# A change to a kernel

A Trainium2 kernel in raw Bass. Each change is traced through the code before it is run; then its result is given, and at the end why.

## The inputs

The reference program's inputs, by name, type and shape:

~~~text
x: float32 [3125, 128]
src: int32 [53125]
dst: int32 [53125]
edge_attr_4: float32 [53125, 4]
edge_type_64: int32 [53125]
L0_gnn_W_w: float32 [128, 128]
L0_gnn_W_b: float32 [128]
L0_gnn_a_w: float32 [4, 64]
L0_gnn_a_b: float32 [4]
L1_gnn_W: float32 [128, 128]
L2_gnn_agg_W: float32 [128, 128]
L2_gnn_agg_b: float32 [128]
L2_gnn_edge_W1: float32 [4, 128]
L2_gnn_edge_b1: float32 [128]
L2_gnn_edge_W2: float32 [128, 1]
L2_gnn_edge_b2: float32 [1]
L2_gnn_upd_W1: float32 [256, 128]
L2_gnn_upd_b1: float32 [128]
L2_gnn_upd_W2: float32 [128, 128]
L2_gnn_upd_b2: float32 [128]
L2_gnn_ln_g: float32 [128]
L2_gnn_ln_b: float32 [128]
L2_gnn_res_W: float32 [128, 128]
L3_gnn_W_self: float32 [128, 128]
L3_gnn_b_self: float32 [128]
L3_gnn_W_msg: float32 [128, 128]
L3_gnn_b_msg: float32 [128]
L3_gnn_rel_emb: float32 [64, 128]
~~~

## The kernel

This version passes the check below. Parts that the changes do not touch are left out, as marked.

~~~python
import concourse.bass as bass
from concourse import mybir
from contextlib import ExitStack
fp32 = mybir.dt.float32
bf16 = mybir.dt.bfloat16
fp32r = mybir.dt.float32r
i32 = mybir.dt.int32
ALU = mybir.AluOpType
ACT = mybir.ActivationFunctionType
AX = mybir.AxisListType.X
P = 128
F = 128
# ... lines 13 to 15 left out
ROW0 = F + H
KW = F + 2 * H
KB = 3
# ... lines 19 to 24 stand in the diff
NREL = 64
BIG = 1.0e30
PAD_DST = 1000000
# ... lines 28 to 31 left out
RBUF = 2
OBUF = 3
ABUF = 6
XBUF = 4
ACH = 5
CBUF = 6
RG = 3
RANK0 = 4096.0
def gnn_kernel(nc, ins, out):
    N = ins["x"].shape[0]
    E = ins["src"].shape[0]
    NB = -(-N // P)
    LASTR = N - (NB - 1) * P
    NN = NB * P
# ... lines 46 to 51 left out
    JN = NB + 1
    NT = NB * JN
    HT = JN // 2
    HW = HT * P
    NU = 2 * NB
    NBATCH = -(-NT // BT)
    BANKS = -(-NB // 4)
# ... lines 59 to 79 left out
    def blocks(i):
        return range(4 * i, min(4 * i + 4, NB))
    def nodes(i):
        return slice(blocks(i)[0], blocks(i)[-1] + 1)
# ... lines 84 to 87 left out
    def width(i):
        return len(blocks(i)) * P
# ... lines 90 to 98 left out
        q = [q for q in range(BANKS) if b in even(q)][0]
        return 4 * q + b - even(q)[0]
    def even_need(i):
# ... lines 102 to 107 stand in the diff
        return range(RG * g, min(RG * g + RG, NB))
    def kgroup(i):
        return range(KB * i, min(KB * i + KB, NB))
    tab = [nc.dram_tensor("tab0", (NN, ROW0), fp32, kind="Internal").ap()]
    tab += [nc.dram_tensor(f"tab{n}", (NN, F), fp32, kind="Internal").ap() for n in (1, 2, 3)]
    ndt = nc.dram_tensor("ndt", (NN, 2 * H), fp32, kind="Internal").ap()
    rows_d = nc.dram_tensor("rows_d", (2, NT * P), bf16, kind="Internal").ap()
    adj_d = nc.dram_tensor("adj_d", (BANKS, P, NB, 4 * P), bf16, kind="Internal").ap()
    crel_d = nc.dram_tensor("crel_d", (BANKS, NREL, 4 * P), fp32, kind="Internal").ap()
    rc_d = nc.dram_tensor("rc_d", (1, NN), fp32, kind="Internal").ap()
    ctx = ExitStack()
    with ctx:
        def sb(name, shape, dt=fp32):
            return ctx.enter_context(nc.sbuf_tensor(name, shape, dt))
        def sem(name):
            return ctx.enter_context(nc.semaphore(name))
# ... lines 124 to 135 left out
        ring = sb("ring", [P, 16640], bf16)
        big = sb("big", [P, 12928])
        X = sb("X", [P, NB, F])
        XT = sb("XT", [P, NN])
        T0 = sb("T0", [P, NB, ROW0])
        bias3 = T0[:, :, 0:F]
        T1_0, RC_0, AG_0, NX_0, BIG_W = 0, 3200, 6400, 9728, 12928
        T1f = big[:, T1_0:T1_0 + NN]
        T1 = T1f.rearrange("p (b f) -> p b f", f=F)
# ... lines 145 to 148 left out
        NX = big[:, NX_0:NX_0 + NN].rearrange("p (b f) -> p b f", f=F)
# ... lines 150 to 174 left out
        OH = ring[:, 0:2 * RG * OHW].rearrange("p (r i c j) -> p r i c j", r=2, i=RG, c=CW)
        CG = CW // 4
        PAIRS = ring[:, 3120:3120 + RG * OHW // 2].rearrange("p (g s j) -> p g s j", s=2, j=JN)
        QUADS = ring[:, 4000:4000 + 2 * RG * CG * JN].rearrange("p (r i g j) -> p r i g j", r=2, i=RG, g=CG)
        Wp = ring[:, 6240:6240 + 2 * PAYS * NBC].rearrange("p (b w c k t) -> p b w c k t", w=2, c=CW, k=3, t=2)
        sb2 = ring[:, 14240:14240 + 2 * RG * CW].rearrange("p (m t) -> p m t", t=2)
        LO = ring[:, 0:2 * P * CW].rearrange("p (r n c) -> p r n c", r=2, c=CW)
        Wk = ring[:, 12240:12240 + 2 * NBC].rearrange("p (b k c) -> p b k c", k=2, c=CW)
        sbm = ring[:, 13240:13240 + NBC].rearrange("p (b c) -> p b c", c=CW)
# ... lines 184 to 189 stand in the diff
        adjf = adjf_r[:, :].rearrange("p (r n) -> p r n", r=XBUF)
        identr = identr_r[:, :]
        crel = ring[:, 9472:9472 + 4 * 4 * P].bitcast(fp32).rearrange("p (r n) -> p r n", r=2)
        crelT = ring[:, 11520:11520 + 4 * CT].bitcast(fp32).rearrange("p (r n) -> p r n", r=2)
        adj3 = ring[:, 0:3 * ACH * 4 * P].rearrange("p (r k n) -> p r k n", r=3, k=ACH)
        crel3 = ring[:, 7680:7680 + 4 * 4 * P].bitcast(fp32).rearrange("p (r n) -> p r n", r=2)
        vo = sb("vo", [P, 3 * BT * (VW + P)])
        vals = vo[:, 0:3 * BT * VW].rearrange("p (r t k) -> p r t k", r=3, t=BT)
        ohd = vo[:, 3 * BT * VW:3 * BT * (VW + P)].rearrange("p (r t k) -> p r t k", r=3, t=BT)
# ... lines 199 to 219 left out
        SLr = sb("SLr", [P, 2, NT], bf16)
        SLd = vo[:, 1700:1700 + JN * BP].bitcast(bf16).rearrange("p (j b t) -> p j b t", j=JN, t=2)
        EWS = sb("EWS", [P, NT])
# ... lines 223 to 233 left out
        iota = sb("iota", [P, P])
# ... lines 235 to 288 left out
        S = sb("S", [4, U, P])
# ... lines 290 to 297 left out
        bself = sb("bself", [P, F])
        bmsg = sb("bmsg", [P, F])
# ... lines 300 to 327 left out
        cnt = sb("cnt", [P, NB])
        rc = sb("rc", [P, NB])
        PS = ctx.enter_context(nc.psum_tensor("PS", [P, 4096], fp32))
        def bank(i):
            return PS[:, 512 * i:512 * (i + 1)]
# ... lines 333 to 396 left out
        row_in = [[sem(f"row_in{k}_{r}") for r in range(RBUF)] for k in range(2)]
        hots_src = sem("hots_src")
        hots_dst = sem("hots_dst")
        gathered_up = sem("gathered_up")
        scattered = sem("scattered")
# ... lines 402 to 404 left out
        vals_ready = sem("vals_ready")
        sums_cp = sem("sums_cp")
        hots_wide = sem("hots_wide")
        cnt_ready = sem("cnt_ready")
# ... lines 409 to 423 left out
        ohs_ready = sem("ohs_ready")
        adj_mm = sem("adj_mm")
        rel_mm = sem("rel_mm")
# ... lines 427 to 439 stand in the diff
        mm2_add = sem("mm2_add")
        silu2 = sem("silu2")
        xr = sem("xr")
# ... lines 443 to 445 left out
        up1 = sem("up1")
        up1_sum = sem("up1_sum")
        up1_act = sem("up1_act")
# ... lines 449 to 456 stand in the diff
        g_tab = sem("g_tab")
        passed = sem("passed")
        g_max = sem("g_max")
# ... lines 460 to 477 left out
        def norm_wait(eng, n, piece=2):
            eng.wait_ge(norm_act, 3 * n - 2 + piece)
            if piece:
                eng.wait_ge(norm_dve, 2 * n - 2 + piece)
        def general_of(eng):
            eng.wait_ge(gen_ready, 1)
            return eng.value_load(gen_i[0:1, 0:1], min_val=0, max_val=1)
# ... lines 485 to 487 left out
            return 2 + NCH * (gen_own(L) + 2 * NB) + (L >= 2)
        def gen_past(L):
# ... lines 490 to 495 stand in the diff
            acts = sum(1 for n in range(s + 1) if on_act(n))
            if acts:
                eng.wait_ge(wide_act, acts)
            if s + 1 - acts:
                eng.wait_ge(wide_dve, s + 1 - acts)
        def chunk_of(s):
            return s // NB * NCK + s % NB // ACH
        def chunk(n):
# ... lines 504 to 510 stand in the diff
        @block.sync
        def _(sp):
# ... lines 513 to 530 left out
            sp.dma_start(X[:, 0:HNB, :], ins["x"][0:HNB * P, :].rearrange("(b p) f -> p b f", p=P)).then_inc(x_in, 16)
            sp.dma_start(X[:, HNB:NB - 1, :], ins["x"][HNB * P:(NB - 1) * P, :].rearrange("(b p) f -> p b f", p=P)).then_inc(x_in, 16)
            sp.dma_start(X[0:LASTR, NB - 1, :], ins["x"][(NB - 1) * P:N, :]).then_inc(x_in, 16)
# ... lines 534 to 546 left out
            def row_load(k, h, sem_, to=rows):
                sp.dma_start(to[:, k, h % RBUF, :], rows_d[k:k + 1, h * HW:(h + 1) * HW].to_broadcast([P, HW])).then_inc(sem_[h % RBUF], 16)
# ... lines 549 to 565 left out
            for h in range(RBUF, NU):
                if h >= 2 * RBUF:
                    sp.wait_ge(hots_src, 2 * (h - RBUF + 1))
                row_load(0, h, row_in[0])
                row_load(1, h, row_in[1])
            general = general_of(sp)
            with sp.If(general == 1):
                sp.dma_start(tab[0].rearrange("(b p) f -> p b f", p=P), T0[:, :, :]).then_inc(g_tab, 16)
                sp.wait_ge(g_nodes, 1)
                sp.dma_start(ndt.rearrange("(b p) f -> p b f", p=P), nodeE).then_inc(g_tab, 16)
# ... lines 576 to 578 left out
            sp.dma_start(rcB, rc_d.to_broadcast([P, NN])).then_inc(rc_out, 16)
            for q in range(BANKS):
                w = even_width(q)
# ... lines 582 to 606 stand in the diff
                    n = q * NCK + i
                    c0, c1 = i * ACH, min(i * ACH + ACH, NB)
                    if n == 3:
                        norm_wait(sp, 3)
# ... lines 611 to 620 stand in the diff
            for piece, (b0_, b1_) in enumerate(PIECES):
                norm_wait(sp, 5, piece)
                b1_ = min(b1_, NB - 1)
                sp.dma_start(out[b0_ * P:b1_ * P, :].rearrange("(b p) f -> p b f", p=P), X[:, b0_:b1_, :]).then_inc(out_done, 16)
            sp.dma_start(out[(NB - 1) * P:N, :], X[0:LASTR, NB - 1, :]).then_inc(out_done, 16)
            sp.wait_ge(out_done, 16 * 4)
        @block.gpsimd
        def _(pool):
            G = nc.gpsimd
            G.iota(iota_i[:, :], pattern=[[1, P]], base=0, channel_multiplier=0).then_inc(iotas, 1)
            G.iota(m16_i[:, :], pattern=[[0, P // 16], [1, 16]], base=0, channel_multiplier=0).then_inc(iotas, 1)
            G.iota(pcol_i[:, :], pattern=[[0, 1]], base=0, channel_multiplier=1).then_inc(iotas, 1)
            G.iota(thr_i[:, :], pattern=[[P, NB]], base=0, channel_multiplier=0).then_inc(iotas, 1)
            pool.wait_ge(consts, 1)
            G.memset(attr[MAIN:P, :], 0.0).then_inc(pool_consts, 1)
            pool.wait_ge(pool_consts, 1)
            G.memset(zeros[:, :], 0.0).then_inc(pool_consts, 1)
            G.memset(onesb[:, :], 1.0).then_inc(pool_consts, 1)
            G.memset(SLc[:, :, :, :], 0.0).then_inc(pool_consts, 1)
            G.memset(attrS[:, :, ATT:ATW], 1.0).then_inc(pool_consts, 1)
            pool.wait_ge(iotas, 4)
            G.tensor_copy(IJ[:, :], iota_i[:, 1:JN + 1]).then_inc(pool_consts, 1)
            G.tensor_copy(IB, iota_i[:, 1:NB + 1].unsqueeze(2).to_broadcast([P, NB, CW])).then_inc(pool_consts, 1)
            pool.wait_ge(base_ready, 1)
            pool.wait_ge(fields_ready, 1)
            for b in range(NB):
                at = pool.value_load(cbi[0:1, b:b + 1], min_val=0, max_val=NCH - CW)
                G.tensor_copy(Wk[:, b, :, :], comb[:, 0:2, bass.ds(at, CW)])
                G.tensor_copy(Wp[:, b, 0, :, :, :], comb[:, 2:5, bass.ds(at, CW)].rearrange("p k c -> p c k").unsqueeze(3).to_broadcast([P, CW, 3, 2])).then_inc(win_cp, 1)
            pool.wait_ge(attr_tr, 4)
            G.tensor_copy(IN, iota_i[:, :].unsqueeze(2).to_broadcast([P, P, CW])).then_inc(pool_consts, 1)
            for h in range(2):
                cs = slice(16 * HALF[h][0], 16 * (HALF[h][-1] + 1))
                pool.wait_ge(ew_act, 3 * h + 2)
                G.tensor_tensor(ewr[:, cs], EW[:, cs], ewp[:, 0, cs], ALU.subtract).then_inc(ew_sub, 1)
                pool.wait_ge(ew_act, 3 * h + 3)
                pool.wait_ge(ew_sub, 2 * h + 1)
                G.tensor_tensor(ewp[:, 2, cs], ewr[:, cs], ewp[:, 1, cs], ALU.subtract).then_inc(ew_sub, 1)
                pool.wait_ge(ew_sub, 2 * h + 2)
                for b in (range(0, EARLY), range(EARLY, NB))[h]:
                    at = pool.value_load(cbi[0:1, b:b + 1], min_val=0, max_val=NCH - CW)
                    G.tensor_copy(Wp[:, b, 1, :, :, :], ewp[:, :, bass.ds(at, CW)].rearrange("p k c -> p c k").unsqueeze(3).to_broadcast([P, CW, 3, 2])).then_inc(win_ew, 1)
            pool.wait_ge(place_done, NB)
            G.memset(vals[:, :, :, ROW0:VW], 1.0).then_inc(ones_col, 1)
            general = general_of(pool)
            def sums_gather(L):
                wide = ROW0 if L == 0 else F
                kind, ago = min(L, 1), max(L - 1, 0) * NCH
                with pool.Fori(0, NCH) as c:
                    pool.wait_ge(g_idxs[kind], c + (ago + 1))
                    pool.sem_inc(passed, 1)
                    G.indirect_dma_start(g_row[:, 0:wide], None, tab[L],
                                         bass.IndirectOffsetOnAxis(ap=g_idx[:, 0:1], axis=0)).then_inc(g_got[kind], 16)
                    if L == 0:
                        G.indirect_dma_start(g_nd, None, ndt,
                                             bass.IndirectOffsetOnAxis(ap=g_dix[:, 0:1], axis=0)).then_inc(g_got[kind], 16)
                    if L == 3:
                        G.indirect_dma_start(g_rel, None, ins["rel_emb"],
                                             bass.IndirectOffsetOnAxis(ap=g_dix[:, 0:1], axis=0)).then_inc(g_got[kind], 16)
            with pool.If(general == 1):
                pool.wait_ge(g_tab, 16)
                with pool.Fori(0, NCH) as c:
                    pool.wait_ge(g_max_i, c + 1)
                    pool.sem_inc(passed, 1)
                    G.indirect_dma_start(g_row, None, tab[0],
                                         bass.IndirectOffsetOnAxis(ap=g_idx[:, 0:1], axis=0)).then_inc(g_max_got, 16)
                pool.wait_ge(g_tab, 32)
# ... lines 688 to 690 left out
                pool.wait_ge(g_self, 1)
                G.tensor_tensor(NX.rearrange("p b (h f) -> p b h f", h=H), T0[:, :, 0:F].rearrange("p b (h f) -> p b h f", h=H),
                                wself[:, :, :].unsqueeze(3).to_broadcast([P, NB, H, FH]), ALU.mult).then_inc(g_self, 1)
# ... lines 694 to 717 stand in the diff
        def turn_steps(n):
            return [m for m in (2 * (n - REST), 2 * (n - REST) + 1) if 0 <= m < BANKS]
        def key_steps(n):
# ... lines 721 to 735 left out
        def xt_wait(eng, n, i):
            if i < HBANK:
                eng.wait_ge(xt_dve, (n - 1) * HBANK + i + 1)
            else:
                eng.wait_ge(xt_act, (n - 1) * (BANKS - HBANK) + i - HBANK + 1)
        @block.scalar
        def _(act):
# ... lines 743 to 840 left out
            def slots_twice(some):
# ... lines 842 to 844 left out
                C.copy(SLr2[:, ts, :], SLr[:, 1, ts].unsqueeze(2).to_broadcast([P, n, 2])).then_inc(pairs_ready, 1)
            def hots_widened(k, turn):
                n = len(batch(k))
                act.wait_ge(hots_dst, turn * NBATCH + k + 1)
                if k >= 3:
                    act.wait_ge(scattered, turn * NT + batch_end(k - 3))
# ... lines 851 to 888 left out
            def sums_copy(b):
                act.wait_ge(scattered, (b + 1) * JN)
                C.copy(SUMS[:, b, :], bank(6 + b % 2)[:, 0:VW]).then_inc(sums_cp, 1)
            for k in range(NBATCH):
                n = len(batch(k))
                act.wait_ge(z_ready, k + 1)
                if k >= 3:
                    act.wait_ge(scattered, batch_end(k - 3))
                C.activation(vals[:, k % 3, 0:n, F:ROW0], lz[:, k % 2, 0:n, :], ACT.Exp, bias=negc[:, 0:1]).then_inc(w_ready, 1)
# ... lines 898 to 906 left out
            general = general_of(act)
# ... lines 908 to 913 left out
            def deviations(n, h):
                s = slice(*((0, HNB), (HNB, NB))[h])
                act.wait_ge(var_ready, 2 * n - 1 + h)
                C.activation(rstd[:, s], mb[:, s], ACT.Sqrt, bias=eps[:, 0:1], scale=1.0 / F).then_inc(std_ready, 1)
# ... lines 918 to 931 left out
            def split(n, src, ready):
                for i in range(BANKS + 1):
                    if i < BANKS:
                        ready(i)
                        C.copy(XP[:, nodes(i), 0, :], src[:, nodes(i), :]).then_inc(xp_top, 1)
                    if i:
                        act.wait_ge(xp_rest, BANKS * n + i)
                        C.copy(XP[:, nodes(i - 1), 1, :], AG[:, cols(i - 1)].rearrange("p (b f) -> p b f", f=F)).then_inc(xp_mid, 1)
            C.copy(SLd, SLc[:, 1, :, :].unsqueeze(3).to_broadcast([P, JN, BP, 2])).then_inc(pairs_ready, 1)
            def round_rows(n, i):
                norm_wait(act, n, piece_of(i))
                C.copy(XH[:, nodes(i), :], X[:, nodes(i), :]).then_inc(xp_top, 1)
# ... lines 944 to 946 left out
            scaled_rows(X, range(0, QNB))
            for i in range(QBANK):
                round_rows(1, i)
            scaled_rows(X, range(QNB, HNB - 4))
# ... lines 951 to 953 left out
            scaled_rows(X, ACT2)
            act.wait_ge(rc_tr, 1)
            C.copy(crow[:, :], bank(7)[0:NB, 0:P]).then_inc(rc_cp, 1)
            def rel_rows(q):
# ... lines 958 to 964 stand in the diff
                for b in range(NB):
                    s = q * NB + b
                    act.wait_ge(adj_mm, s + 1)
                    if s >= XBUF:
# ... lines 969 to 975 stand in the diff
                    if q and b == 4:
                        rel_rows(q - 1)
                act.wait_ge(rel_mm, (q + 1) * NB)
                C.copy(crelT[:, q % 2, 0:w // 2], bank(5 + q % 2)[:, 0:w // 2]).then_inc(crelT_cp, 1)
            rel_rows(BANKS - 1)
            normalise(2, X)
            copy_xt(1)
            for i in range(BANKS):
# ... lines 984 to 999 stand in the diff
            normalise(3, T1)
            normalise(4, X)
# ... lines 1002 to 1004 left out
            for s in range(BANKS * NB):
                if on_act(s):
                    to, raw = to_widen(act, s)
                    C.copy(to, raw).then_inc(wide_act, 1)
            normalise(5, X)
        @block.vector
        def _(dve):
            done = [0]
            V = nc.vector
            def link(instr):
                done[0] += 1
                instr.then_inc(dve_order, 1)
                dve.wait_ge(dve_order, done[0])
            def loose(instr):
                done[0] += 1
                instr.then_inc(dve_order, 1)
                return done[0]
# ... lines 1022 to 1026 left out
            V.memset(X[:, NB - 1, :], 0.0).then_inc(padded, 1)
# ... lines 1028 to 1036 left out
            V.tensor_scalar(edge_f[0:NG, 2, :], edge_f[0:NG, 2, :], 0.0, float(NREL - 1), ALU.max, ALU.min).then_inc(edge_cast, 1)
# ... lines 1038 to 1066 left out
            V.tensor_scalar(comb[:, 4, :], TY[:, :], -float(NREL), None, ALU.add).then_inc(fields_ready, 1)
# ... lines 1068 to 1150 left out
            link(V.tensor_scalar(ov[:, :, :], rank[:, :, :], float(P), None, ALU.is_ge))
            loose(V.scalar_tensor_tensor(lo[:, :, :], ov[:, :, :], -float(P), rank[:, :, :], ALU.mult, ALU.add))
            link(V.tensor_tensor(dg[:, :, :], sbm, IB, ALU.is_equal))
            link(V.scalar_tensor_tensor(jr[:, :, :], dg[:, :, :], float(JN), sbm, ALU.mult, ALU.subtract))
            link(V.tensor_tensor(jr[:, :, :], jr[:, :, :], ov[:, :, :], ALU.mult))
            link(V.tensor_tensor(jr2[:, :, :, :].rearrange("p b c t -> p (b c) t"),
                                 jr[:, :, :].rearrange("p b c -> p (b c)").unsqueeze(2).to_broadcast([P, NBC, 2]),
                                 sbm.rearrange("p b c -> p (b c)").unsqueeze(2).to_broadcast([P, NBC, 2]), ALU.add))
            def slot_weights(b):
                dve.wait_ge(slots_cp, b + 1)
                v = bank(5 + b % 2)[:, 3 * JN:6 * JN].rearrange("p (k j) -> p j k", k=3)
                V.tensor_reduce(EWS[:, b * JN:(b + 1) * JN], v, AX, ALU.add).then_inc(ews_done, 1)
# ... lines 1163 to 1169 stand in the diff
                n = len(batch(k))
                if k >= 3:
                    dve.wait_ge(hots_wide, turn * NBATCH + k - 2)
                t = batch(k)
                dve.wait_ge(pairs_ready, 4 if turn else 1 + (t[-1] >= (NB - 1) * JN))
                V.tensor_tensor(ohb[:, k % 3, 0:n, :].rearrange("p t (h d) -> p t h d", d=2),
                                iotab[:, :].rearrange("p (h d) -> p h d", d=2).unsqueeze(1).to_broadcast([P, n, P // 2, 2]),
                                SLr2[:, t[0]:t[-1] + 1, :].unsqueeze(2).to_broadcast([P, n, P // 2, 2]), ALU.is_equal).then_inc(hots_dst, 1)
            def first_need(h):
                return max(0, (HT * h) // BT - 4)
# ... lines 1180 to 1236 left out
            def gathered(k, c0, c1):
                n = len(batch(k))
                a = -(-n // 3)
                v = PS[:, (k % 3) * 1024:(k % 3) * 1024 + 512 * a].rearrange("p (a m) -> p a m", a=a)
                return v[:, :, 0:GW * min(n, 3)].rearrange("p a (i m) -> p a i m", m=GW)[:, :, :, c0:c1]
# ... lines 1242 to 1261 left out
            def own_group(i, step):
                if step == 0:
                    dve.wait_ge(sums_cp, blocks(i)[-1] + 1)
# ... lines 1265 to 1267 left out
            for k in range(NBATCH):
                n = len(batch(k))
                a = -(-n // 3)
                dve.wait_ge(gathered_up, batch_end(k))
                zk = z[:, k % 2, 0:n, :].rearrange("p (a i) h -> p a i h", a=a)
                V.tensor_reduce(zk, gathered(k, F, F + 4 * H).rearrange("p a i (t h) -> p a i h t", t=4), AX, ALU.add).then_inc(z_step, 1)
# ... lines 1274 to 1283 left out
                V.tensor_tensor(va[:, :, :, 0:F].rearrange("p a i (h f) -> p a i h f", h=H),
                                gathered(k, 0, F).rearrange("p a i (h f) -> p a i h f", h=H),
                                va[:, :, :, F:ROW0].unsqueeze(4).to_broadcast([P, a, n // a, H, FH]), ALU.mult).then_inc(vals_ready, 1)
# ... lines 1287 to 1292 left out
            def sums(L):
                kind, K, past = min(L, 1), gen_own(L), gen_past(L)
# ... lines 1295 to 1306 left out
                dve.wait_ge(g_step[kind], past + 2)
                with dve.Fori(0, NCH) as c:
                    m = dve.snap(c * (K + 2 * NB))
                    if L == 0:
                        V.tensor_scalar(g_dcl, SD[:, 1, bass.ds(c, 1)], float(N - 1), None, ALU.min).then_inc(g_step[kind], 1)
# ... lines 1312 to 1343 left out
            general = general_of(dve)
# ... lines 1345 to 1383 left out
            V.reciprocal(rc[:, :], rc[:, :]).then_inc(cnt_ready, 1)
# ... lines 1385 to 1404 left out
            def normalise(dst, *steps):
# ... lines 1406 to 1420 left out
                def scale(h):
# ... lines 1422 to 1442 left out
            def split(n, src):
                def low(i):
                    dve.wait_ge(xp_mid, BANKS * (n - 1) + i + 1)
                    V.tensor_tensor(XP[:, nodes(i), 2, :], AG[:, cols(i)].rearrange("p (b f) -> p b f", f=F), XP[:, nodes(i), 1, :], ALU.subtract).then_inc(xp_low, 1)
                for i in range(BANKS):
                    dve.wait_ge(xp_top, BANKS * n + i + 1)
                    V.tensor_tensor(AG[:, cols(i)].rearrange("p (b f) -> p b f", f=F), src[:, nodes(i), :], XP[:, nodes(i), 0, :], ALU.subtract).then_inc(xp_rest, 1)
# ... lines 1450 to 1452 left out
            def set_hots(q, j, buf):
# ... lines 1454 to 1460 left out
                V.tensor_tensor(buf[:, 2 * OH1:2 * OH1 + CT].rearrange("p (n b) -> p n b", b=4), IN1[:, P - NREL:P, :],
                                d[:, 2, :].unsqueeze(1).to_broadcast([P, NREL, 4]), ALU.is_equal).then_inc(ohs_ready, 1)
# ... lines 1463 to 1468 left out
            for q in range(BANKS):
                if q >= 2:
                    dve.wait_ge(rel_mm, (q - 1) * NB)
                if q:
                    set_hots(q, NB, ohx[:, q % 2, :])
                for b in range(NB):
                    s = q * NB + b
                    if s >= 3:
                        dve.wait_ge(rel_mm, s - 2)
                    set_hots(q, b, ohs[:, s % 3, :])
                    if q == 0:
                        for i in range(BANKS):
                            if b == min(1 + i, NB - 1):
                                dve.wait_ge(xp_top, i + 1)
                                V.tensor_tensor(XL[:, nodes(i), :], X[:, nodes(i), :], XH[:, nodes(i), :].bitcast(fp32), ALU.subtract).then_inc(xp_rest, 1)
# ... lines 1484 to 1493 left out
            for i in range(BANKS):
                dve.wait_ge(mm2, i + 1)
                V.tensor_tensor(NX[:, nodes(i), :], psum4(i), bagg[:, :].unsqueeze(1).to_broadcast([P, len(blocks(i)), F]), ALU.add).then_inc(mm2_add, 1)
            split(1, T1)
            for i in range(BANKS):
                dve.wait_ge(silu2, i + 1)
                dve.wait_ge(xr, i + 1)
                V.tensor_tensor(NX[:, nodes(i), :], psum4(i), bu2[:, :].unsqueeze(1).to_broadcast([P, len(blocks(i)), F]), ALU.add).then_inc(xr_add, 1)
            loose(V.tensor_tensor(X[:, :, :], X[:, :, :], lnb[:, :].unsqueeze(1).to_broadcast([P, NB, F]), ALU.add))
            def sums_out2(q):
                dve.wait_ge(scattered, NT + JN * (blocks(q)[-1] + 1))
# ... lines 1505 to 1507 left out
            def sums_at(k):
                return [q for q in range(BANKS) if k == (JN * (blocks(q)[-1] + 1) - 1) // BT + 3]
# ... lines 1510 to 1512 left out
            for k in range(NBATCH):
                n = len(batch(k))
                a = -(-n // 3)
                if k:
                    for h in units_at(k):
# ... lines 1518 to 1527 stand in the diff
                if (JN * (blocks(q)[-1] + 1) - 1) // BT + 3 >= NBATCH:
                    sums_out2(q)
            with dve.If(general == 1):
# ... lines 1531 to 1538 left out
            def add_update(i):
                dve.wait_ge(up2, i + 1)
                return loose(V.tensor_tensor(NX[:, nodes(i), :], psum4(i), NX[:, nodes(i), :], ALU.add))
            for i in range(2):
                hidden_sum(i)
            normalise(T1, hidden_ahead, add_update, stats)
            def add_xb(i):
                dve.wait_ge(g_done, i + 1)
                return loose(V.tensor_tensor(NX[:, nodes(i), :], T1[:, nodes(i), :], X[:, nodes(i), :], ALU.add))
            normalise(X, add_xb, stats)
            for i in range(BANKS):
# ... lines 1550 to 1556 stand in the diff
                V.tensor_tensor(NX[:, nodes(i), :], psum4(i), bias3[:, nodes(i), :], ALU.add).then_inc(xr_add, 1)
            def sums_out3(q):
                dve.wait_ge(acc, BANKS + q + 1)
                V.tensor_tensor(AG[:, even_cols(q)], bank(6 + q % 2)[:, 0:even_width(q)], rcB[:, even_cols(q)], ALU.mult).then_inc(ag_ready, 1)
            for s in range(BANKS * NB):
                if not on_act(s):
                    to, raw = to_widen(dve, s)
# ... lines 1564 to 1570 stand in the diff
            settle()
            with dve.If(general == 1):
                sums(3)
            def add_message(i):
                dve.wait_ge(post, BANKS + i + 1)
                return loose(V.tensor_tensor(NX[:, nodes(i), :], psum4(i), NX[:, nodes(i), :], ALU.add))
            normalise(X, add_message, stats)
        @block.tensor
        def _(pe):
# ... lines 1580 to 1627 left out
            def rank_sums(b):
# ... lines 1629 to 1632 left out
                to = bank(5 + b % 3)
# ... lines 1634 to 1687 left out
            def slot_rows(q):
                n = len(blocks(q)) * JN
                pe.wait_ge(slots_cp, blocks(q)[-1] + 1)
# ... lines 1691 to 1695 left out
            def keys(i):
# ... lines 1697 to 1701 left out
                for k, b in enumerate(kgroup(i)):
                    to = bank(i % 4)[:, k * KW:(k + 1) * KW]
# ... lines 1704 to 1753 left out
            def spot(k, i):
                return (k % 3) * 1024 + 512 * (i // 3) + GW * (i % 3)
            def gather0(k):
                if k >= 3:
                    pe.wait_ge(vals_ready, k - 2)
                for i, t in enumerate(batch(k)):
                    h, l = t // HT, t % HT
                    pe.wait_ge(hots_src, 2 * h + 2)
                    to = spot(k, i)
# ... lines 1763 to 1793 left out
            def sums(L):
                kind, K, past = min(L, 1), gen_own(L), gen_past(L)
# ... lines 1796 to 1802 left out
                with pe.Fori(0, NCH) as c, pe.Fori(0, NB) as w:
                    m = pe.snap(c * (K + 2 * NB) + w * 2)
                    pe.wait_ge(g_step[kind], m + (past + K + 3))
# ... lines 1806 to 1809 left out
                pe.wait_ge(g_step[kind], past + gen_total(L))
            general = general_of(pe)
# ... lines 1812 to 1820 left out
            pe.wait_ge(cnt_ready, 1)
            T.transpose(bank(7)[0:NB, 0:P], rc[:, :], ident[:, :]).then_inc(rc_tr, 1)
            def build(s):
                q, b = s // NB, s % NB
                if b == 0:
                    pe.wait_ge(ohs_ready, q * JN + 2)
# ... lines 1827 to 1830 left out
                pe.wait_ge(ohs_ready, q * JN + b + 2)
# ... lines 1832 to 1850 left out
                o.then_inc(rel_mm, 1)
# ... lines 1852 to 1859 left out
            def apply1(s):
# ... lines 1861 to 1867 left out
                to = bank(3 + q % 2)
# ... lines 1869 to 1916 left out
                pe.wait_ge(xr_add, i + 1)
                T.matmul(PS[:, cols(i)], Wu1[:, 0, :], XT[:, cols(i)], start=True, stop=True).then_inc(upx, 1)
            pe.wait_ge(upx_cp, BANKS)
# ... lines 1920 to 1931 stand in the diff
                    o.then_inc(gathered_up, 1)
# ... lines 1933 to 1938 stand in the diff
                    if j == 0 and b % 4 == 0 and q >= 2:
                        pe.wait_ge(ag_ready, 1 * BANKS + q - 1)
                    T.matmul(bank(6 + q % 2)[:, (b % 4) * P:(b % 4 + 1) * P], vals[:, k % 3, i, 0:F], ohd[:, k % 3, i, :],
                             start=j == 0, stop=j == JN - 1).then_inc(scattered, 1)
            gather2(0)
            gather2(1)
            for k in range(NBATCH):
                if k + 2 < NBATCH:
                    gather2(k + 2)
                scatter2(k)
            with pe.If(general == 1):
# ... lines 1950 to 1966 left out
            for q in range(BANKS):
                w = even_width(q)
                to = bank(6 + q % 2)
                if q >= 2:
                    pe.wait_ge(ag_ready, 2 * BANKS + q - 1)
                for b in range(NB):
                    s = q * NB + b
                    widened(pe, s)
# ... lines 1975 to 1981 stand in the diff
            dense(post, lambda i: pe.wait_ge(ag_ready, 2 * BANKS + (even_need(i) if i < 6 else BANKS)), [(AG, WmT[:, :])])
_INS = {'x': 'x', 'src': 'src', 'dst': 'dst', 'attr': 'edge_attr_4', 'typ': 'edge_type_64',
        'W_w': 'L0_gnn_W_w', 'W_b': 'L0_gnn_W_b', 'a_w': 'L0_gnn_a_w', 'a_b': 'L0_gnn_a_b', 'W1': 'L1_gnn_W',
# ... lines 1985 to 2004 left out
~~~

## The check

Each version is built for the chip and then run in the instruction-level simulator with its race detector on. The run must end, and the outputs must be finite and agree with the reference within bounds. A version can fail by a data race, a semaphore race, a deadlock, NaN or inf, wrong values, a read of memory that it has not written, or a refusal by the build. The simulator fills memory that was never written with NaN and refuses most reads of bytes that still belong to an earlier tile.

## Change 1, to the kernel above

~~~diff
--- before.py
+++ after.py
@@ -19,6 +19,8 @@
 VW = ROW0 + 1
 GW = 160
 BT = 6
+FAR = 2
+GBUF = 4
 ATT = 96
 ATK = ATT + 3
 ATW = ATK + 1
@@ -102,6 +104,16 @@
         return 1 + [q for q in range(BANKS) if blocks(i)[-1] in even(q)][0]
     def batch(k):
         return range(BT * k, min(BT * k + BT, NT))
+    def near(k):
+        return batch(k)[:BT - FAR] if len(batch(k)) == BT else batch(k)
+    def far(k):
+        return batch(k)[len(near(k)):]
+    def near_until(t):
+        return sum(1 for k in range(NBATCH) for n in near(k) if n < t)
+    def far_batches(k):
+        return sum(1 for n in range(k + 1) if len(far(n)))
+    def far_uses(k):
+        return sum(1 for n in range(k % 3, k + 1, 3) if len(far(n)))
     def source(t):
         return t % JN if t % JN < NB else t // JN
     def trio(g):
@@ -184,6 +196,8 @@
         IB = ring[:, 13740:13740 + NBC].rearrange("p (b c) -> p b c", c=CW)
         OH1 = 128 * 4
         CT = NREL * 4
+        far_row = ring[:, RBUF * HW:RBUF * HW + 2 * NT].bitcast(i32)
+        far_sum = ring[:, RBUF * HW + 2 * NT:RBUF * HW + 4 * NT].bitcast(fp32)
         ohs = ring[:, 0:3 * (2 * OH1 + CT)].rearrange("p (r n) -> p r n", r=3)
         ohx = ring[:, 3840:3840 + 2 * (2 * OH1 + CT)].rearrange("p (r n) -> p r n", r=2)
         adj = ring[:, 6400:6400 + ABUF * 4 * P].rearrange("p (r n) -> p r n", r=ABUF)
@@ -427,13 +441,13 @@
         adj_cp = sem("adj_cp")
         adjf_cp = sem("adjf_cp")
         identr_ready = sem("identr_ready")
-        adj_out = [sem(f"adj_out{n}") for n in range(ABUF)]
+        adj_io = [sem(f"adj_io{n}") for n in range(ABUF)]
         applied = sem("applied")
         acc = sem("acc")
         crel_cp = sem("crel_cp")
         crel_tr = sem("crel_tr")
         crelT_cp = sem("crelT_cp")
-        crel_out = [sem(f"crel_out{n}") for n in range(2)]
+        crel_io = [sem(f"crel_io{n}") for n in range(2)]
         ag_ready = sem("ag_ready")
         post = sem("post")
         mm2 = sem("mm2")
@@ -449,8 +463,10 @@
         up2 = sem("up2")
         g_done = sem("g_done")
         bias3_step = sem("bias3_step")
-        adj_in = [sem(f"adj_in{n}") for n in range(CBUF)]
-        crel_in = [sem(f"crel_in{n}") for n in range(2)]
+        rows2_out = sem("rows2_out")
+        far_step = sem("far_step")
+        far_in = [sem(f"far_in{n}") for n in range(3)]
+        far_ready = sem("far_ready")
         wide_act = sem("wide_act")
         wide_dve = sem("wide_dve")
         out_done = sem("out_done")
@@ -490,6 +506,10 @@
             return sum(gen_total(n) for n in range(1, L))
         def batch_end(k):
             return min(BT * (k + 1), NT)
+        def adj_stored(r):
+            return 16 * len(range(r, BANKS * NB, ABUF))
+        def crel_stored(r):
+            return 16 * len(range(r, BANKS, 2))
         def on_act(s):
             return s % 2 == 0
         def widened(eng, s):
@@ -504,7 +524,7 @@
             return adj3[:, n % CBUF, :, :] if n % CBUF < 3 else adj3v[:, n % CBUF - 3, :, :]
         def to_widen(eng, s):
             n = chunk_of(s)
-            eng.wait_ge(adj_in[n % CBUF], 16 * (n // CBUF + 1))
+            eng.wait_ge(adj_io[n % CBUF], adj_stored(n % CBUF) + 16 * (n // CBUF + 1))
             eng.wait_ge(applied, NB * BANKS + max(0, s - XBUF + 1))
             w = even_width(s // NB)
             return adjf[:, s % XBUF, 0:w], chunk(n)[:, s % NB % ACH, 0:w]
@@ -582,25 +602,27 @@
                 for b in range(NB):
                     s = q * NB + b
                     sp.wait_ge(adj_cp, s + 1)
-                    sp.dma_start(adj_d[q][:, b, 0:w], adj[:, s % ABUF, 0:w]).then_inc(adj_out[s % ABUF], 16)
+                    sp.dma_start(adj_d[q][:, b, 0:w], adj[:, s % ABUF, 0:w]).then_inc(adj_io[s % ABUF], 16)
                 sp.wait_ge(crel_cp, q + 1)
-                sp.dma_start(crel_d[q][:, 0:w], crel[0:NREL, q % 2, 0:w]).then_inc(crel_out[q % 2], 16)
+                sp.dma_start(crel_d[q][:, 0:w], crel[0:NREL, q % 2, 0:w]).then_inc(crel_io[q % 2], 16)
             with sp.If(general == 1):
                 norm_wait(sp, 1)
                 sp.dma_start(tab[1].rearrange("(b p) f -> p b f", p=P), X[:, :, :]).then_inc(g_tab, 16)
             for r in range(ABUF):
-                sp.wait_ge(adj_out[r], 16 * len(range(r, BANKS * NB, ABUF)))
+                sp.wait_ge(adj_io[r], adj_stored(r))
             for r in range(2):
-                sp.wait_ge(crel_out[r], 16 * len(range(r, BANKS, 2)))
+                sp.wait_ge(crel_io[r], crel_stored(r))
             sp.wait_ge(applied, BANKS * NB)
-            with sp.If(general == 1):
-                sp.wait_ge(silu2, BANKS)
-                sp.dma_start(tab[2].rearrange("(b p) f -> p b f", p=P), T1).then_inc(g_tab, 16)
             for h in range(NU):
                 if h >= RBUF:
                     sp.wait_ge(hots_src, 2 * NU + h - RBUF + 1)
                 row_load(0, h, row_in[0])
-            sp.wait_ge(gathered_up, 2 * NT)
+                if h == RBUF - 1:
+                    for i in range(BANKS):
+                        sp.wait_ge(silu2, i + 1)
+                        sp.dma_start(tab[2].rearrange("(b p) f -> p b f", p=P)[:, nodes(i), :], T1[:, nodes(i), :]).then_inc(rows2_out, 16)
+            sp.wait_ge(gathered_up, NT + near_until(NT))
+            sp.wait_ge(far_ready, far_batches(NBATCH - 1))
             for q in range(BANKS):
                 w = even_width(q)
                 for i in range(NCK):
@@ -611,10 +633,10 @@
                     if n >= CBUF:
                         m = n - CBUF
                         widened(sp, m // NCK * NB + min(m % NCK * ACH + ACH, NB) - 1)
-                    sp.dma_start(chunk(n)[:, 0:c1 - c0, 0:w], adj_d[q][:, c0:c1, 0:w]).then_inc(adj_in[n % CBUF], 16)
+                    sp.dma_start(chunk(n)[:, 0:c1 - c0, 0:w], adj_d[q][:, c0:c1, 0:w]).then_inc(adj_io[n % CBUF], 16)
                 if q >= 2:
                     sp.wait_ge(acc, BANKS + q - 1)
-                sp.dma_start(crel3[0:NREL, q % 2, 0:w], crel_d[q][:, 0:w]).then_inc(crel_in[q % 2], 16)
+                sp.dma_start(crel3[0:NREL, q % 2, 0:w], crel_d[q][:, 0:w]).then_inc(crel_io[q % 2], 16)
             with sp.If(general == 1):
                 norm_wait(sp, 4)
                 sp.dma_start(tab[3].rearrange("(b p) f -> p b f", p=P), X[:, :, :]).then_inc(g_tab, 16)
@@ -694,24 +716,36 @@
             with pool.If(general == 1):
                 pool.wait_ge(g_tab, 48)
                 sums_gather(1)
-            pool.wait_ge(cnt_ready, 1)
-            for i in range(BANKS):
-                s = nodes(i)
-                n = len(blocks(i))
-                pool.wait_ge(gathered_up, NT + NT * (i + 1) // (BANKS + 2))
-                G.tensor_tensor(bias3[:, s, :], cnt[:, s].unsqueeze(2).to_broadcast([P, n, F]),
-                                bmsg[:, :].unsqueeze(1).to_broadcast([P, n, F]), ALU.mult).then_inc(bias3_step, 1)
-                pool.wait_ge(bias3_step, 2 * i + 1)
-                G.tensor_tensor(bias3[:, s, :], bias3[:, s, :], bself[:, :].unsqueeze(1).to_broadcast([P, n, F]), ALU.add).then_inc(bias3_step, 1)
+            pool.wait_ge(rel_mm, BANKS * NB)
+            pool.wait_ge(ohs_ready, BANKS * JN)
+            G.iota(far_row, pattern=[[0, NB], [P, JN]], base=P, channel_multiplier=0).then_inc(far_step, 1)
+            pool.wait_ge(far_step, 1)
+            G.iota(far_row.rearrange("p (b j) -> p b j", j=JN)[:, :, NB], pattern=[[P, NB]], base=P, channel_multiplier=0).then_inc(far_step, 1)
+            pool.wait_ge(far_step, 2)
+            G.tensor_copy(far_sum, far_row).then_inc(far_step, 1)
+            pool.wait_ge(far_step, 3)
+            G.tensor_tensor(far_sum, far_sum, SLr[:, 0, :], ALU.add).then_inc(far_step, 1)
+            pool.wait_ge(far_step, 4)
+            G.tensor_scalar(far_sum, far_sum, float(NN - 1), None, ALU.min).then_inc(far_step, 1)
+            pool.wait_ge(far_step, 5)
+            G.tensor_copy(far_row, far_sum).then_inc(far_step, 1)
+            pool.wait_ge(far_step, 6)
+            pool.wait_ge(rows2_out, 16 * BANKS)
+            for k in range(NBATCH):
+                if len(far(k)):
+                    if k >= 3:
+                        pool.wait_ge(scattered, NT + batch_end(k - 3))
+                    for t in far(k):
+                        G.indirect_dma_start(vals[:, k % 3, t - BT * k, 0:F], None, tab[2],
+                                             bass.IndirectOffsetOnAxis(ap=far_row[:, t:t + 1], axis=0)).then_inc(far_in[k % 3], 16)
             with pool.If(general == 1):
-                pool.wait_ge(g_tab, 64)
                 sums_gather(2)
             for i in range(BANKS):
                 norm_wait(pool, 3, piece_of(i))
                 G.tensor_tensor(T1[:, nodes(i), :], T1[:, nodes(i), :],
                                 lng[:, :].unsqueeze(1).to_broadcast([P, len(blocks(i)), F]), ALU.mult).then_inc(g_done, 1)
             with pool.If(general == 1):
-                pool.wait_ge(g_tab, 80)
+                pool.wait_ge(g_tab, 64)
                 sums_gather(3)
         KEY0 = REST - (-BANKS // 2)
         NSTEP = max(NB + 3, KEY0 + KGROUPS + 2)
@@ -958,7 +992,7 @@
                 w = even_width(q)
                 act.wait_ge(crel_tr, q + 1)
                 if q >= 2:
-                    act.wait_ge(crel_out[q % 2], 16 * (q // 2))
+                    act.wait_ge(crel_io[q % 2], 16 * (q // 2))
                 C.copy(crel[0:NREL, q % 2, 0:w], bank(7)[0:NREL, 0:w]).then_inc(crel_cp, 1)
             for q in range(BANKS):
                 w = even_width(q)
@@ -969,7 +1003,7 @@
                         act.wait_ge(applied, s - XBUF + 1)
                     C.copy(adjf[:, s % XBUF, 0:w], bank(s % 3)[:, 0:w]).then_inc(adjf_cp, 1)
                     if s >= ABUF:
-                        act.wait_ge(adj_out[s % ABUF], 16 * (s // ABUF))
+                        act.wait_ge(adj_io[s % ABUF], 16 * (s // ABUF))
                     C.copy(adj[:, s % ABUF, 0:w], bank(s % 3)[:, 0:w]).then_inc(adj_cp, 1)
                     if q == 0 and b % 2 == 0 and HBANK - 1 + b // 2 < BANKS:
                         round_rows(1, HBANK - 1 + b // 2)
@@ -984,16 +1018,30 @@
                 act.wait_ge(mm2_add, i + 1)
                 C.activation(T1[:, nodes(i), :], NX[:, nodes(i), :], ACT.Silu).then_inc(silu2, 1)
             split(1, T1, lambda i: act.wait_ge(silu2, i + 1))
-            with act.If(general == 1):
-                act.wait_ge(g_tab, 64)
+            act.wait_ge(rows2_out, 16 * BANKS)
             for i in range(BANKS):
                 act.wait_ge(upx, i + 1)
                 act.wait_ge(xp_rest, BANKS + i + 1)
                 C.activation(T1f[:, cols(i)], PS[:, cols(i)], ACT.Identity, bias=bu1[:, 0:1]).then_inc(upx_cp, 1)
             act.wait_ge(upx, BANKS)
             slots_twice(range(0, NB))
+            def far_scaled(k):
+                if len(far(k)):
+                    act.wait_ge(far_in[k % 3], 16 * FAR * far_uses(k))
+                    for t in far(k):
+                        v = vals[:, k % 3, t - BT * k, 0:F]
+                        o = C.activation(v, v, ACT.Copy, scale=EWS[:, t:t + 1])
+                    o.then_inc(far_ready, 1)
+            act.wait_ge(cnt_ready, 1)
             for k in range(NBATCH):
                 hots_widened(k, 1)
+                if k:
+                    far_scaled(k - 1)
+                if k < NB:
+                    o = C.activation(bias3[:, k, :], bmsg[:, :], ACT.Copy, scale=cnt[:, k:k + 1])
+                    if k == NB - 1:
+                        o.then_inc(bias3_step, 1)
+            far_scaled(NBATCH - 1)
             for i in range(BANKS):
                 act.wait_ge(up1_sum, i + 1)
                 C.activation(T1f[:, cols(i)], T1f[:, cols(i)], ACT.Silu).then_inc(up1_act, 1)
@@ -1163,7 +1211,8 @@
             def edge_hots(h, k, turn):
                 dve.wait_ge(row_in[k][h % RBUF], 16 * ((turn * NU + h) // RBUF + 1))
                 if h >= OBUF:
-                    dve.wait_ge(gathered_up, turn * NT + (h - OBUF + 1) * HT)
+                    past = (h - OBUF + 1) * HT
+                    dve.wait_ge(gathered_up, NT + near_until(past) if turn else past)
                 raw = rows0 if turn == 0 and h < RBUF else rows
                 V.tensor_scalar(ohT[:, k, h % OBUF, :], raw[:, k, h % RBUF, :], pcolm[:, 0:1], None, ALU.is_equal).then_inc(hots_src, 1)
             def dst_hots(k, turn):
@@ -1518,10 +1567,11 @@
                         edge_hots(h, 0, 1)
                 if k + 1 < NBATCH:
                     dst_hots(k + 1, 1)
-                dve.wait_ge(gathered_up, NT + batch_end(k))
-                t = batch(k)
-                V.tensor_tensor(vals[:, k % 3, 0:n, 0:F].rearrange("p (a i) f -> p a i f", a=a), gathered(k, 0, F),
-                                EWS[:, t[0]:t[-1] + 1].rearrange("p (a i) -> p a i", a=a).unsqueeze(3).to_broadcast([P, a, n // a, F]), ALU.mult).then_inc(vals_ready, 1)
+                t = near(k)
+                n = len(t)
+                dve.wait_ge(gathered_up, NT + near_until(t[-1] + 1))
+                V.tensor_tensor(vals[:, k % 3, 0:n, 0:F], bank(k % GBUF)[:, 0:n * F].rearrange("p (i f) -> p i f", f=F),
+                                EWS[:, t[0]:t[-1] + 1].unsqueeze(2).to_broadcast([P, n, F]), ALU.mult).then_inc(vals_ready, 1)
                 for q in sums_at(k):
                     sums_out2(q)
             for q in range(BANKS):
@@ -1550,7 +1600,7 @@
                 dve.wait_ge(xp_top, 2 * BANKS + i + 1)
                 V.tensor_tensor(XL3[:, nodes(i), :], X[:, nodes(i), :], XH[:, nodes(i), :].bitcast(fp32), ALU.subtract).then_inc(xp_rest, 1)
             copy_xt(2)
-            dve.wait_ge(bias3_step, 2 * BANKS)
+            dve.wait_ge(bias3_step, 1)
             norm_wait(dve, 4)
             for i in range(BANKS):
                 dve.wait_ge(xr, BANKS + i + 1)
@@ -1564,7 +1614,9 @@
                     V.tensor_copy(to, raw).then_inc(wide_dve, 1)
                 if s == 8:
                     dve.wait_ge(xr_add, 2 * BANKS)
-                    loose(V.tensor_tensor(NX[:, :, :], NX[:, :, :], X[:, :, :], ALU.add))
+                    link(V.tensor_tensor(NX[:, :, :], NX[:, :, :], X[:, :, :], ALU.add))
+                if s == 24:
+                    loose(V.tensor_tensor(NX[:, :, :], NX[:, :, :], bself[:, :].unsqueeze(1).to_broadcast([P, NB, F]), ALU.add))
                 if s >= NB and s % NB == 4:
                     sums_out3(s // NB - 1)
             sums_out3(BANKS - 1)
@@ -1920,12 +1972,12 @@
             pe.wait_ge(xp_low, BANKS)
             pe.wait_ge(xp_mid, BANKS)
             def gather2(k):
-                if k >= 3:
-                    pe.wait_ge(vals_ready, NBATCH + k - 2)
-                for i, t in enumerate(batch(k)):
+                if k >= GBUF:
+                    pe.wait_ge(vals_ready, NBATCH + k - GBUF + 1)
+                for i, t in enumerate(near(k)):
                     h, l = t // HT, t % HT
                     pe.wait_ge(hots_src, 2 * NU + h + 1)
-                    to = spot(k, i)
+                    to = 512 * (k % GBUF) + i * F
                     for part in range(3):
                         o = T.matmul(PS[:, to:to + F], ohT[:, 0, h % OBUF, l * P:(l + 1) * P], XP[:, source(t), part, :],
                                      start=part == 0, stop=part == 2)
@@ -1933,6 +1985,8 @@
             def scatter2(k):
                 pe.wait_ge(hots_wide, NBATCH + k + 1)
                 pe.wait_ge(vals_ready, NBATCH + k + 1)
+                if len(far(k)):
+                    pe.wait_ge(far_ready, far_batches(k))
                 for i, t in enumerate(batch(k)):
                     b, j = t // JN, t % JN
                     q = b // 4
@@ -1975,7 +2029,7 @@
                     for part, xs in enumerate((XH, XL3)):
                         o = T.matmul(to[:, 0:w], xs[:, b, :], adjf[:, s % XBUF, 0:w], start=b == 0 and part == 0, stop=False, skip_group_check=True)
                     o.then_inc(applied, 1)
-                pe.wait_ge(crel_in[q % 2], 16 * (q // 2 + 1))
+                pe.wait_ge(crel_io[q % 2], crel_stored(q % 2) + 16 * (q // 2 + 1))
                 T.matmul(to[:, 0:w], rel[:, :], crel3[0:NREL, q % 2, 0:w], start=False, stop=True, skip_group_check=True).then_inc(acc, 1)
             with pe.If(general == 1):
                 sums(3)
~~~

### Trace

1. Hunks in order.
   - New constants FAR=2 and GBUF=4.
   - Helpers near, far, near_until, far_batches, far_uses.
   - far_row and far_sum views of `ring`.
   - adj_out/adj_in merge into adj_io, and crel_out/crel_in into crel_io. New semaphores rows2_out, far_step, far_in[3], far_ready.
   - adj_stored and crel_stored; to_widen waits on the merged count.
   - sync: stores and loads on merged semaphores, tab[2] stored always in seven pieces, new waits before the adj3 loads.
   - gpsimd: bias3 work removed, far indices and indirect gathers into `vals` added, g_tab counts lowered.
   - scalar: rows2_out wait, far_scaled, bias3 writes.
   - vector: near counts, PSUM source `bank(k % GBUF)`, bias3_step 1, bself added at s == 24.
   - tensor: gather2 on near tiles, four banks; scatter2 waits far_ready; crel_io wait.

2. Sizes. NX_0 - AG_0 and the 3200 stride give NN=3200, NB=25, so JN=26, NT=650, HT=13, HW=1664, NU=50, BANKS=7, NBATCH=109. GW=160 against `F + 4 * H` gives H=8, ROW0=136, VW=137. Batches 0 to 107 have six tiles, near four and far two. Batch 108 has two tiles, both near. Near total is 108*4+2=434; far_batches(108)=108.

3. Do stores and loads on adj_io confuse a wait? Slot r=0 has 30 stores, 480. Scalar waits `16 * (s // ABUF)` before adj_cp for s, and the store of s follows adj_cp, so at most one store per semaphore is unawaited. Sync then waits `adj_stored(r)` for all six before any load. Chunk 0 is awaited at 496 and chunk 6 at 512. Chunk 6 is issued only after `widened(sp, ...)` of chunk 0, whose engines had awaited 496. ABUF equals CBUF, so the indexing agrees. crel_io: the load of q=2 follows `acc` BANKS+1, after tensor's wait for q=0. Each value has one meaning.

4. Where do far_row and far_sum lie? far_row takes ring elements 3328 to 4628 (650 int32), far_sum 4628 to 5928. ohs ends at 3840, ohx spans 3840 to 6400, adj begins at 6400. The gpsimd waits `rel_mm` 175 and `ohs_ready` 182 cover the hot-tile writes and the matmuls that close on rel_mm. 182 is consistent: `build` waits `q * JN + b + 2`, so JN per q. The declaration of `rows` is left out; second-turn loads use only k=0, 2*1664=3328 elements if it starts at ring 0, which is what the offset `RBUF * HW` fits. The later adj3 loads overwrite 0 to 7680, but sync first waits far_ready 108. Each of those follows far_in, so every offset read is over.

5. Index values. The first iota gives P+P*j for each b; the second replaces column NB by P+P*b, matching `source(t)`. Does base=P push rows one block too far? The one-hot compares rows with `pcolm`, whose definition is left out; with slots stored as local-P and 0 for empty, the sum is P*j+local, and an empty slot gives at most 3200, clamped by `float(NN - 1)`. The clamp fits exactly that encoding. An empty slot then reads a finite row, to be multiplied by its EWS weight. Every in-place gpsimd step has a far_step wait, as the Trainium skill demands for dependent Pool instructions; the strict rule concerns other cores' partitions, and here even same-partition steps wait.

6. tab[2]. The sync pieces wait `silu2` i+1 and increment rows2_out; gpsimd waits 112 before gathering, so no partial DMA count is trusted. Scalar waits 112 before `C.activation(T1f...)` overwrites T1. silu2 needs no second-turn row tile, so placing the stores after h=1 blocks nothing in the printed lines. In the general path g_tab now counts tab0, ndt, tab1, tab3: 16, 32, 48, 64, and the last wait is 64. sums_gather(2) follows the rows2_out wait.

7. The far destination. vals slot 2 spans vo 1644 to 2466; SLd starts at 1700 and overlaps. For k<3 no scattered wait is made: does a gather destroy live SLd? set_hots takes its dst values before ohs_ready, and all 182 were awaited, and rows2_out puts the gathers later still. For k>=3, `scattered` NT+batch_end(k-3) frees the slot. k=3: scatter2(0) waited far_ready 1, so the DMA of batch 3 into slot 0 comes after its read.

8. far_in. k=0 waits 32 on far_in[0], k=3 waits 64, k=107 (slot 2, 36th use) waits 1152. The next pair on that semaphore starts only after the previous batch was scattered, hence after its far_in wait. Both DMAs of a pair are needed in full for the value. The scalar pair increments far_ready on the second activation; the Trainium skill gives ScalarE a strict FIFO queue. `scale=EWS[:, t:t + 1]` is a per-partition SBUF fp32 pointer, legal for ACTIVATE.

9. PSUM. Near tiles fill 4*128=512 fp32, one bank. gather2(4) waits vals_ready NBATCH+1: vector has finished batch 0 in bank 0. gather2(108) waits NBATCH+105, batch 104. Scatter stays in banks 6 and 7. Each three-part group closes before the next start in its bank, so cleared bits harm nothing. upx_cp 7 precedes gather2(0).

10. Vector's vals write for k still needs scatter k-3 done. gather2(k) stands after scatter2(k-3) on tensor, and matmuls complete in program order, so the gathered_up wait carries it. near_until(t[-1]+1): k=0 gives 4, k=50 gives 204, k=108 gives 434. edge_hots h=3 waits near_until(13)=9: tiles 0-3, 6-9, 12. Correct.

11. Cycle? scatter2(k) needs far_scaled(k), issued after hots_widened(k+1). That needs dst_hots(k+1), issued by vector in iteration k before vals(k), and scattered of k-2. scatter2(k-2) needs far_scaled(k-2), two scalar iterations earlier. edge_hots in iteration k needs gathers up to batch k, issued before scatter2(k-1). Final trip: `far_scaled(NBATCH - 1)` is empty, and far_scaled(107) runs at k=108. No cycle appears.

12. bias3. Scalar writes cnt*bmsg for k=0..24, increments once at the end, and vector waits 1. bself is added once to NX at s=24, after the linked X addition at s=8; `settle()` precedes add_message. Values agree. Earlier T0 uses in general mode end before layer 1 normalises, so scalar is behind them. The load waits for bmsg and bself are left out; their consumers now stand at comparably late points.

13. No fault followed from the printed lines. The riskiest access is the indirect gather into reused vals slots, closed by `pool.wait_ge(scattered, NT + batch_end(k - 3))` together with scatter2's far_ready wait; residual risk lies in aliases of ring and vo that are left out. The forecast is a pass.

Verdict before the run: it passes the check (chance of passing: 75 in 100).

### Result

The version passed the check. It also gave the right result on a Trainium2 chip.

## Why change 1 passed

A near version failed with a data race:

~~~text
RaceCondition: Single-core race (core 0)
WRITE(ring) without proper synchronization with prior op READ(ring) that updates far_in1 to 1136, but this WRITE only waited on far_in1 >= 1120. The current op is SDMA packets on HWDGE queue of SP (qSPDynamicHW) engines 0,1,2,3,4,5,6,7,8,9,10,11,12,13,14,15 (#381 on engine 0).
Prior Instruction I-2729 :  PL DMACopy out=[dt.float32@vo_set+1330:[[4698, 128], [1, 128]]] in=[dt.float32@tab2_set:[[128, 3200], [1, 128]], dt.int32@ring_set+2304:[[8320, 128], [1, 1]], R[Pool_last_index_2727]] queue=qPoolDynamic mode=Copy oob_is_err=True cce_op=AluOpType.bypass single_packet=False ant_dge_precooked=False  update:S[far_in1]+=16
[cut]
~~~

From that version to this one:

~~~diff
--- before.py
+++ after.py
@@ -197,6 +197,6 @@
         OH1 = 128 * 4
         CT = NREL * 4
-        far_row = ring[:, 3328:3328 + 2 * NT].bitcast(i32)
-        far_sum = ring[:, 4640:4640 + 2 * NT].bitcast(fp32)
+        far_row = ring[:, RBUF * HW:RBUF * HW + 2 * NT].bitcast(i32)
+        far_sum = ring[:, RBUF * HW + 2 * NT:RBUF * HW + 4 * NT].bitcast(fp32)
         ohs = ring[:, 0:3 * (2 * OH1 + CT)].rearrange("p (r n) -> p r n", r=3)
         ohx = ring[:, 3840:3840 + 2 * (2 * OH1 + CT)].rearrange("p (r n) -> p r n", r=2)
@@ -623,4 +623,5 @@
                         sp.dma_start(tab[2].rearrange("(b p) f -> p b f", p=P)[:, nodes(i), :], T1[:, nodes(i), :]).then_inc(rows2_out, 16)
             sp.wait_ge(gathered_up, NT + near_until(NT))
+            sp.wait_ge(far_ready, far_batches(NBATCH - 1))
             for q in range(BANKS):
                 w = even_width(q)
~~~

The easiest break is the reuse of `ring`. Indirect gathers read their row offsets from `far_row`, and the later `chunk(n)` loads from sync land on the same bytes.

The near version lacked `sp.wait_ge(far_ready, far_batches(NBATCH - 1))`. Its last guard was `gathered_up` at `NT + near_until(NT)`, whose second-turn part counts only near tiles. The final near gather, `gather2(108)`, follows `scatter2(105)` on tensor. That proves the far batches through 105, so on `far_in[1]` through k=103: 35 uses, 70 gathers, 1120.

The message says exactly that: the write waited for 1120, while the read raises the count to 1136. The read is at int32 offset 2304; less the start 1664 of `far_row` that is t=640, the first far tile of batch 106. The SP write is likely chunk 1, whose slot covers elements 2560 to 5120; the message does not name its instruction.

The added wait asks for `far_ready` 108. Scalar raises it only after `act.wait_ge(far_in[k % 3], 16 * FAR * far_uses(k))`, so all gathers have completed. The deciding rule, from the message and the code, is that a DMA write needs a wait covering the completion of a prior read of the same bytes by a DMA on another queue. The Trainium skill likewise makes a DMA's full semaphore count the proof of its completion. The near version on a chip: not run.

The trace in hindsight. Step 4 decided it: "sync first waits far_ready 108. Each of those follows far_in".

Step 2 is false in naming `NX_0 - AG_0` as a source of NN=3200: that difference is 3328, while the other strides and the 3200 rows of `tab2_set` in the message do give 3200. It is also false in "gives H=8, ROW0=136, VW=137". The message's `vo` offset 1330 is ten VW, and its row of 4698 is 18*(VW+128), so VW=133, ROW0=132, H=4. Step 7 is therefore false in "vals slot 2 spans vo 1644 to 2466": the span is 1596 to 2394. The overlap with SLd at 1700 remains, so the question there was still due.

Step 4's start of `rows`, step 5's slot encoding, step 7's account of `set_hots` and step 12's T0 uses rested on left-out lines. The pass settles the doubts about ring and vo aliases for the simulator's run; the chip run gave the right result.

To carry over. When part of a batch moves from matmuls to indirect DMAs, recheck each wait that counted the matmuls before reusing a buffer: the buffer holding the DMA offsets also needs a wait covering the last DMA's completion.
